# A change to a kernel

A Trainium2 kernel in raw Bass. Each change is traced through the code before it is run; then its result is given, and at the end why.

## The inputs

The reference program's inputs, by name, type and shape:

~~~text
L0_attn_x: float32 [4, 1024, 256]
L0_attn_Wc_down: float32 [256, 128]
L0_attn_Wq_up: float32 [128, 256]
L0_attn_Wkv_up: float32 [128, 32]
L0_attn_Wc_proj: float32 [256, 256]
L0_ffn_centroids: float32 [8, 256]
L0_ffn_ln_g: float32 [8, 256]
L0_ffn_ln_b: float32 [8, 256]
L0_ffn_W1: float32 [8, 256, 1024]
L0_ffn_b1: float32 [8, 1024]
L0_ffn_W2: float32 [8, 1024, 256]
L0_ffn_b2: float32 [8, 256]
~~~

## The kernel

This version passes the check below. Parts that the changes do not touch are left out, as marked.

~~~python
from contextlib import ExitStack
import concourse.bass as bass
import concourse.mybir as mybir
F32 = mybir.dt.float32
BF16 = mybir.dt.bfloat16
I32 = mybir.dt.int32
U32 = mybir.dt.uint32
ALU = mybir.AluOpType
ACT = mybir.ActivationFunctionType
AX = mybir.AxisListType.X
ds = bass.ds
P = 128
B, T, D = 4, 1024, 256
NTOK = B * T
NT = NTOK // P
# ... lines 16 to 58 left out
def misc_events(g, more):
    return [(n, s) for n, s in MISC[g] if more or n in ("o0", "p1", "o1") or (n == "m" and g < NG - 1)]
def misc_at(b, g, name, more):
    before = [n for k in range(g) for n, _ in misc_events(k, more)]
    before += [n for n, _ in misc_events(g, more)]
    k = len([n for kk in range(g) for n, _ in misc_events(kk, more)])
    return len(MISC_FIRST) + b * MISC_BATCH + before.index(name, k)
def past(eng, sem, n):
    if not isinstance(n, int) or n > 0:
        eng.wait_ge(sem, n)
def alone(eng, spare):
    eng.sem_inc(spare, 1)
# ... lines 71 to 94 left out
def attention(nc, eps, started, spare, x, Wc_down, Wq_up, Wkv_up, ident, identb, Y, W1s, w1_v, w1_in):
    with ExitStack() as ctx:
# ... lines 97 to 124 left out
        with ExitStack() as c2:
            sb2 = lambda name, shape, dt=F32: c2.enter_context(nc.sbuf_tensor(name, shape, dt))
            ps2 = lambda name, shape, dt=F32: c2.enter_context(nc.psum_tensor(name, shape, dt))
            sem2 = lambda name: c2.enter_context(nc.semaphore(name))
# ... lines 129 to 163 left out
            def _(pool):
# ... lines 165 to 168 left out
                for m in (ident, identb):
                    pool.affine_select(out=m[:, :], in_=m[:, :], compare_op=ALU.not_equal, fill=1.0, base=0,
                                       pattern=[[-1, P]], channel_multiplier=1).then_inc(s_id, 1)
                m = causal[:, NQ - P:NQ]
                pool.affine_select(out=m, in_=m, compare_op=ALU.is_ge, fill=LOWEST, base=0,
# ... lines 174 to 179 left out
            def _(dve):
                dve.memset(eps[:, :], EPS).then_inc(started, 1)
                with dve.Fori(0, N1 // 2) as t2:
# ... lines 183 to 199 left out
            def _(pe):
                pe.wait_ge(s_id, 6)
                pe.wait_ge(s_w, 48)
                with pe.Fori(0, N1) as t:
# ... lines 204 to 213 left out
            def _(act):
                act.wait_ge(started, 1)
                with act.Fori(0, N1) as t:
# ... lines 217 to 270 left out
        def loops(eng, body):
            with eng.Fori(0, B - 1) as b:
# ... lines 273 to 277 left out
        def _(pe):
# ... lines 279 to 300 left out
            def maxes(r, g, key, n):
                h, (i, c, w, _) = n // len(MAXES), MAXES[n % len(MAXES)]
                if n >= RB or not isinstance(r, int) or r:
# ... lines 304 to 326 left out
            def group(b, g, more):
# ... lines 328 to 330 left out
                take = after < NG or more
# ... lines 332 to 339 left out
                for s, (c, j, off) in enumerate(STEPS):
# ... lines 341 to 350 left out
                    for name, at in misc_events(g, more):
                        k = misc_at(b, g, name, more)
# ... lines 353 to 370 left out
                if g == NG - 1:
                    for s in range(len(STEPS) - LAG, len(STEPS)):
                        pv(n, s, False, True)
                    out_t(n, 1, misc_at(b, g, "o1", more))
# ... lines 375 to 391 left out
        def _(act):
            def piece(bn, name, k):
                act.wait_ge(misc_ready, k + 1)
                if not isinstance(bn, int) or bn:
# ... lines 396 to 398 left out
                if is_kv(name):
                    c = int(name[-1])
                    if not isinstance(bn, int) or bn:
# ... lines 402 to 410 left out
            def group(b, g, more):
                n = b * NG + g
                for s, (c, j, off) in enumerate(STEPS):
# ... lines 414 to 420 left out
                    for name, at in misc_events(g, more):
                        if name in PIECES and s == at:
                            piece(b + 1, name, misc_at(b, g, name, more))
# ... lines 424 to 441 left out
        def _(dve):
            def piece(bn, name, k, stage):
                if stage == 0:
# ... lines 445 to 447 left out
                    past(dve, part3, piece_no(bn, name))
# ... lines 449 to 451 left out
                else:
                    dve.wait_ge(resid, piece_no(bn, name) + 1)
                    dve.sem_inc(misc_free, 1)
            def values(bn, k, stage):
                if stage == 0:
                    dve.wait_ge(misc_ready, k + 1)
                    past(dve, kv_now, 2 * bn)
                    v = misc[:, 0:TB * 2 * HD].rearrange("p (j d) -> p j d", j=TB)
                    dve.tensor_copy(VN[:, :, 0:HD], v[:, :, HD:2 * HD]).then_inc(v_next, 1)
                else:
                    dve.wait_ge(v_next, bn + 1)
                    dve.sem_inc(misc_free, 1)
            def take_max(r, n, par):
# ... lines 465 to 467 left out
                if diag:
                    if n >= 2 or not isinstance(r, int) or r:
# ... lines 470 to 476 left out
            def neg_max(r, par, stage):
                if stage == 0:
                    dve.wait_ge(sm_done, NM * (r + 1))
                    past(dve, mt_ready, r)
# ... lines 481 to 494 left out
            def max_rows(r, g, k, stage):
# ... lines 496 to 500 left out
                else:
                    dve.wait_ge(mt_ready, r + 1)
                    dve.sem_inc(misc_free, 1)
# ... lines 504 to 520 left out
            def group(b, g, more):
                n = b * NG + g
                take = g + 2 < NG or more
                if g == 0:
                    keys_now(b)
                def use(name, stage):
                    k = misc_at(b, g, name, more)
# ... lines 528 to 535 left out
                have_m = g < NG - 1 or more
                done = 0
                for s in range(len(STEPS)):
                    count = MAX_OF[s] if take else 0
                    chain = NMS if have_m and s == 0 else 0
                    names = [name for name, at in misc_events(g, more) if at == s]
# ... lines 542 to 569 left out
        def _(pool):
            def piece(bn, name):
# ... lines 572 to 574 left out
                if not isinstance(bn, int) or bn:
# ... lines 576 to 578 left out
            def group(b, g, more):
                n = b * NG + g
                for s, (c, j, off) in enumerate(STEPS):
                    if s in DIAG:
# ... lines 583 to 585 left out
                        pool.affine_select(out=p, in_=p, compare_op=ALU.is_ge, fill=0.0, base=0,
                                           pattern=[[0, GH], [1, P]], channel_multiplier=-1).then_inc(masked, 1)
                    for name, at in misc_events(g, more):
# ... lines 589 to 594 left out
        def _(sp):
# ... lines 596 to 613 left out
            def group(b, g, more):
# ... lines 615 to 617 left out
                elif more:
                    send_max(n + 1, 0)
                if more:
# ... lines 621 to 637 left out
def route(nc, started, spare, x, Wc_proj, centroids, ident, eps, Y, W2s, w2_v, w2_in, x1_dram, IDX, EX):
    with ExitStack() as ctx:
# ... lines 640 to 642 left out
        QT = 4
        NQD = NT // QT
        CT = sb("CT", [P, DC, E])
        ef = sb("ef", [P, NT])
        with ExitStack() as c2:
            sb2 = lambda name, shape, dt=F32: c2.enter_context(nc.sbuf_tensor(name, shape, dt))
            sem2 = lambda name: c2.enter_context(nc.semaphore(name))
# ... lines 650 to 654 left out
            X = [sb2(f"XQ{k}", [P, QT, D]) for k in range(2)]
            XA = sb2("XA", [P, QT, D])
            XF = sb2("XF", [P, QT, D])
            XFT = sb2("XFT", [P, DC, QT * P])
            st = sb2("st2", [P, 2 * QT, 6])
            mv = sb2("mv2", [P, 2 * QT, 2])
            sd = sb2("sd2", [P, 2 * QT])
            rs = sb2("rs2", [P, 2 * QT])
            nt = [sb2(f"nt{k}", [P, 2 * QT]) for k in range(3)]
            m8 = sb2("m8", [P, QT, 8])
            i8 = sb2("i8", [P, QT, 8], U32)
            lg = sb2("lg", [P, QT, E])
            ytp = [ps2(f"ytp{c}", [P, QT * P]) for c in range(DC)]
            pj = ps2("pj", [P, QT, D])
            xtp = [ps2(f"xftp{c}", [P, QT * P]) for c in range(DC)]
            lgp = ps2("lgp", [P, QT * E])
            w_in = sem2("wp_in")
            c_ready = sem2("c_ready")
            c_copied = sem2("c_copied")
            x_in = [sem2(f"xq_in{k}") for k in range(2)]
            ys_ready = sem2("ys_ready")
            yt_ready = sem2("yt_ready")
            yt_copied = sem2("yt_copied")
            pj_ready = sem2("pj_ready")
            stats = sem2("stats2")
            aggr = sem2("aggr2")
            sd_ready = sem2("sd2_ready")
            root = sem2("root2")
            xa_ready = sem2("xa_ready")
            x1_ready = sem2("x1_ready")
            x1_out = [sem2(f"x1_out{k}") for k in range(2)]
            xf_ready = sem2("xf_ready")
            xft_ready = sem2("xft_ready")
            xft_copied = sem2("xft_copied")
            lg_ready = sem2("lg_ready")
            top = sem2("top")
            xv = x.rearrange("b (i p) d -> p (b i) d", p=P)
            x1v = x1_dram.rearrange("(i p) d -> p i d", p=P)
            ROOT = 5
            TOP = 2 * QT + 2
            block = c2.enter_context(nc.Block())
            @block.sync
            def _(sp):
                sp.dma_start(Wp[:, :, :], Wc_proj.rearrange("(c p) n -> p c n", p=P)).then_inc(w_in, 16)
                sp.dma_start(Cn[:, :], centroids[:, :]).then_inc(w_in, 16)
                for k in range(2):
                    sp.dma_start(X[k][:, :, :], xv[:, k * QT:(k + 1) * QT, :]).then_inc(x_in[k], 16)
                for t in range(NQD):
                    k = t % 2
                    sp.wait_ge(x1_ready, QT * (t + 1))
                    sp.dma_start(x1v[:, t * QT:(t + 1) * QT, :], X[k][:, :, :]).then_inc(x1_out[k], 16)
                    if t + 2 < NQD:
                        sp.wait_ge(x1_out[k], 16 * (t // 2 + 1))
                        sp.wait_ge(xf_ready, t + 1)
                        sp.dma_start(X[k][:, :, :], xv[:, (t + 2) * QT:(t + 3) * QT, :]).then_inc(x_in[k], 16)
                for k in range(2):
                    sp.wait_ge(x1_out[k], 16 * (NQD // 2))
                for e in range(E):
                    sp.dma_start(W2s[:, e, :].rearrange("p (c d) -> p c d", c=FC), w2_v[e]).then_inc(w2_in, 16)
            @block.gpsimd
            def _(pool):
                with pool.Fori(0, NQD // 2) as t2:
                    for k in range(2):
                        t = 2 * t2 + k
                        pool.wait_ge(x_in[k], 16 * (t2 + 1))
                        for i in range(QT):
                            pool.wait_ge(xa_ready, QT * t + i + 1)
                            pool.tensor_tensor(X[k][:, i, :], X[k][:, i, :], XA[:, i, :], ALU.add)\
                                .then_inc(x1_ready, 1)
            @block.tensor
            def _(pe):
                pe.wait_ge(w_in, 32)
                for c in range(DC):
                    last = pe.transpose(lgp[:, c * E:(c + 1) * E], Cn[:, c * P:(c + 1) * P], ident[0:E, 0:E])
                last.then_inc(c_ready, 1)
                def turn_y(t):
                    pe.wait_ge(ys_ready, t + 1)
                    for c in range(DC):
                        for i in range(QT):
                            last = pe.transpose(ytp[c][:, i * P:(i + 1) * P], YS[:, i, c * P:(c + 1) * P], ident[:, :])
# ... lines 735 to 742 stand in the diff
                    mm.then_inc(pj_ready, 1)
                def logits(t):
                    pe.wait_ge(xf_ready, t + 1)
                    for c in range(DC):
                        for i in range(QT):
# ... lines 748 to 754 stand in the diff
                                           start=c == 0, stop=c == DC - 1)
                    mm.then_inc(lg_ready, 1)
                turn_y(0)
                project(0)
# ... lines 759 to 771 stand in the diff
            def _(act):
                def ys(t):
                    past(act, yt_ready, t)
                    act.activation(YS[:, :, :].rearrange("p t d -> p (t d)"), Y[:, ds(t * (QT * D), QT * D)],
                                   ACT.Copy).then_inc(ys_ready, 1)
                def yt(t):
                    act.wait_ge(yt_ready, t + 1)
                    past(act, pj_ready, t)
                    for c in range(DC):
                        act.activation(YT[:, c, :], ytp[c][:, :], ACT.Copy).then_inc(yt_copied, 1)
                def xft(t):
                    act.wait_ge(xft_ready, t + 1)
                    past(act, lg_ready, t)
                    for c in range(DC):
                        act.activation(XFT[:, c, :], xtp[c][:, :], ACT.Copy).then_inc(xft_copied, 1)
# ... lines 787 to 817 stand in the diff
                        alone(dve, spare)
                        for i in range(QT):
                            dve.max(m8[:, i, :], lg[:, i, :]).then_inc(top, 1)
                    if stage == 2:
                        dve.wait_ge(top, base + 1 + QT)
                        alone(dve, spare)
                        for i in range(QT):
                            dve.max_index(i8[:, i, :], m8[:, i, :], lg[:, i, :]).then_inc(top, 1)
                    if stage == 3:
                        dve.wait_ge(top, base + 1 + 2 * QT)
                        dve.tensor_copy(ef[:, ds(t * QT, QT)], i8[:, :, 0]).then_inc(top, 1)
                def step(t, k, lo=0, hi=2 * QT, seen=True):
                    if hi > QT:
                        past(dve, xa_ready, QT * (t + 1))
                        past(dve, xf_ready, t)
                        for i in range(QT):
                            dve.wait_ge(x1_ready, QT * t + i + 1)
                            alone(dve, spare)
                            last = dve.bn_stats(st[:, QT + i, :], X[k][:, i, :])
                    if lo == 0:
                        dve.wait_ge(pj_ready, t + 2)
                        alone(dve, spare)
                        for i in range(QT):
                            last = dve.bn_stats(st[:, i, :], pj[:, i, :])
                    last.then_inc(stats, 1)
                    dve.wait_ge(stats, t + 2)
                    alone(dve, spare)
                    for i in range(lo, hi):
                        last = dve.bn_aggr(mv[:, i, :], st[:, i, :])
                    last.then_inc(aggr, 1)
                    if seen:
                        argmax(t - 1, 0)
                    n = ROOT * (t + 1)
                    dve.wait_ge(sd_ready, t + 2)
                    dve.reciprocal(rs[:, lo:hi], sd[:, lo:hi]).then_inc(root, 1)
                    if seen:
                        argmax(t - 1, 1)
                    dve.wait_ge(root, n + 1)
                    dve.scalar_tensor_tensor(out=nt[0][:, lo:hi], in0=mv[:, lo:hi, 1], scalar=EPS, in1=rs[:, lo:hi],
                                             op0=ALU.add, op1=ALU.mult).then_inc(root, 1)
                    if seen:
                        argmax(t - 1, 2)
                    dve.wait_ge(root, n + 2)
                    dve.tensor_tensor(nt[1][:, lo:hi], nt[0][:, lo:hi], rs[:, lo:hi], ALU.mult).then_inc(root, 1)
                    if seen:
                        argmax(t - 1, 3)
                    dve.wait_ge(root, n + 3)
                    dve.tensor_scalar(nt[2][:, lo:hi], nt[1][:, lo:hi], -0.5, 1.5, ALU.mult, ALU.add).then_inc(root, 1)
                    dve.wait_ge(root, n + 4)
                    dve.tensor_tensor(nt[0][:, lo:hi], nt[2][:, lo:hi], rs[:, lo:hi], ALU.mult).then_inc(root, 1)
                    dve.wait_ge(root, n + 5)
                    def apply(dst, src, j):
                        return dve.tensor_scalar(dst, src, mv[:, j, 0:1], nt[0][:, j:j + 1], ALU.subtract, ALU.mult)
                    if lo == 0:
                        for i in range(QT):
                            apply(XA[:, i, :], pj[:, i, :], i).then_inc(xa_ready, 1)
                    if hi > QT:
                        past(dve, xft_ready, t)
                        for i in range(QT):
                            last = apply(XF[:, i, :], X[k][:, i, :], QT + i)
                        last.then_inc(xf_ready, 1)
                step(-1, 1, hi=QT, seen=False)
                step(0, 0, seen=False)
                with dve.Fori(0, NQD // 2 - 1) as t2:
                    step(2 * t2 + 1, 1)
                    step(2 * t2 + 2, 0)
                step(NQD - 1, 1, lo=QT)
                for stage in range(4):
                    argmax(NQD - 1, stage)
        with ExitStack() as c3:
            sb3 = lambda name, shape, dt=F32: c3.enter_context(nc.sbuf_tensor(name, shape, dt))
            sem3 = lambda name: c3.enter_context(nc.semaphore(name))
            ps3 = lambda name, shape, dt=F32: c3.enter_context(nc.psum_tensor(name, shape, dt))
            below = sb3("below", [P, P], BF16)
            ones = sb3("ones", [P, P], BF16)
            ints = sb3("ints", [P, P], I32)
            intp = sb3("intp", [P, 1], I32)
            iota = sb3("iota", [P, P])
            part = sb3("part", [P, 1])
            OH = sb3("OH", [P, NT, E], BF16)
# ... lines 898 to 929 left out
            def _(pool):
# ... lines 931 to 933 left out
                pool.iota(ints[:, :], pattern=[[1, P]], base=0, channel_multiplier=0).then_inc(made, 1)
                pool.iota(intp[:, :], pattern=[[0, 1]], base=0, channel_multiplier=1).then_inc(made, 1)
                pool.wait_ge(made, 5)
                pool.affine_select(out=below[:, :], in_=below[:, :], compare_op=ALU.is_gt, fill=0.0, base=0,
# ... lines 938 to 1010 left out
def experts(nc, started, spare, ln_g, ln_b, b1, b2, ident, eps, Y, W1s, w1_in, W2s, w2_in, x1_dram, IDX, EX, out):
    with ExitStack() as ctx:
# ... lines 1013 to 1082 left out
        def _(pool):
            pool.memset(XG[:, :], 0.0).then_inc(zeroed, 1)
            pool.wait_ge(zeroed, 1)
            def gather(t):
                past(pool, x1_kept, t)
# ... lines 1088 to 1098 left out
            def scatter(t):
                past(pool, scattered, 16 * t)
# ... lines 1101 to 1116 left out
            with pool.Fori(1, NS - RING) as t:
# ... lines 1118 to 1121 left out
            with pool.Fori(NS - RING, NS) as t:
# ... lines 1123 to 1125 left out
        def _(pe):
# ... lines 1127 to 1134 left out
            def turn_x(t):
                pe.wait_ge(xn_ready, t + 1)
                past(pe, xnt_ready, DC * t)
# ... lines 1138 to 1140 left out
            def up(t):
                e = expert(pe, t)
                pe.wait_ge(xnt_ready, DC * (t + 1))
                past(pe, hs_ready, FH * t)
# ... lines 1145 to 1149 left out
            def turn_h(t):
                for k in range(2):
                    pe.wait_ge(hs_ready, FH * t + k + 1)
                    past(pe, relued, FC * (t - 1) + FC // 2 * (k + 1))
# ... lines 1154 to 1157 left out
            def down(t):
                e = expert(pe, t)
                past(pe, z0_ready, t)
# ... lines 1161 to 1165 left out
            def step(t, turn=True, more=True):
                turn_h(t)
                if turn:
                    turn_x(t + 2)
                if more:
                    up(t + 1)
                down(t)
# ... lines 1173 to 1175 left out
            step(0)
            with pe.Fori(1, NS - 2) as t:
                step(t)
            step(NS - 2, False)
            step(NS - 1, False, False)
        @block.scalar
        def _(act):
            act.wait_ge(par_ready, 1)
            def roots(t, lo, hi):
                act.wait_ge(aggr, t + AHEAD + 1)
                act.activation(sd[:, lo:hi], mv[:, lo:hi, 1], ACT.Sqrt, bias=eps[:, :]).then_inc(rooted, 1)
            def copy_h(t):
                past(act, ht_ready, 2 * t)
# ... lines 1189 to 1192 left out
            def relu(t):
                e = expert(act, t)
                past(act, y_ready, t)
# ... lines 1196 to 1201 left out
            def step(t, lo, hi, more=True):
                relu(t)
                roots(t, lo, hi)
                if more:
                    copy_h(t + 1)
            for t in range(-AHEAD, 0):
                roots(t, *norms_of(t))
            copy_h(0)
            step(0, *norms_of(0))
            with act.Fori(1, NS - AHEAD) as t:
                step(t, 0, 3)
            for t in range(NS - AHEAD, NS):
                step(t, *norms_of(t), t < NS - 1)
            roots(NS, *norms_of(NS))
        @block.vector
        def _(dve):
# ... lines 1218 to 1220 left out
            def affine(t):
                e = expert(dve, t)
                dve.wait_ge(xt_ready, t + 1)
                past(dve, h_ready, FH * t)
# ... lines 1225 to 1227 left out
            def step(t, lo, hi, turn=True):
                k = t + AHEAD
                a, b, c = t + AHEAD, t + AHEAD - 1, t - 1
                if lo == 0:
                    dve.wait_ge(x1_kept, a + 1)
                    past(dve, xf_ready, a)
                    alone(dve, spare)
                    last = dve.bn_stats(st[:, 0, :], ring(X1, a))
                if lo <= 1 < hi:
                    dve.wait_ge(xf_ready, b + 1)
                    past(dve, xn_ready, b)
                    alone(dve, spare)
                    last = dve.bn_stats(st[:, 1, :], ring(XF, b))
                if hi == 3:
# ... lines 1242 to 1245 left out
                    past(dve, on_ready, c)
# ... lines 1247 to 1253 left out
                for i in range(lo, hi):
# ... lines 1255 to 1257 left out
                dve.reciprocal(rs[:, lo:hi], sd[:, lo:hi]).then_inc(inverted, 1)
# ... lines 1259 to 1261 left out
                if hi == 3:
                    past(dve, o_ready, c)
                    apply(2, on[:, :], z1[:, :]).then_inc(on_ready, 1)
                if lo == 0:
                    apply(0, ring(XF, a), ring(X1, a)).then_inc(xf_ready, 1)
                if lo <= 1 < hi:
                    past(dve, xt_ready, b)
                    apply(1, XN[:, :], ring(XF, b)).then_inc(xn_ready, 1)
                if hi == 3:
                    dve.wait_ge(on_ready, c + 1)
                    past(dve, scattered, 16 * c)
# ... lines 1273 to 1275 left out
            for t in range(-AHEAD, 2):
                step(t, *norms_of(t), t + 2 >= 0)
            with dve.Fori(2, NS - AHEAD) as t:
                step(t, 0, 3)
            for t in range(NS - AHEAD, NS + 1):
                step(t, *norms_of(t), t + 2 < NS)
# ... lines 1282 to 1302 left out
~~~

## The check

Each version is built for the chip and then run in the instruction-level simulator with its race detector on. The run must end, and the outputs must be finite and agree with the reference within bounds. A version can fail by a data race, a semaphore race, a deadlock, NaN or inf, wrong values, a read of memory that it has not written, or a refusal by the build. The simulator fills memory that was never written with NaN and refuses most reads of bytes that still belong to an earlier tile. The race detector takes semaphore waits and drains, with what follows from them, as order. Queue order serves between TensorE's matmuls and transposes, except in the row-tile case below; on another engine it does not order a compute instruction's write after an earlier compute instruction's read, whatever the distance. It also counts as data races, when nothing orders them, two engines on one PSUM bank and 32-partition quadrant, reads included; two matmuls from different row tiles of one tiling mode into one bank and quadrant; and two Pool instructions in which different Q7 cores both read or both write the same 16 partitions, the cores being counted from each operand's start partition. A wait on an engine's compute instruction covers its earlier compute instructions. Most reads of SBUF or PSUM bytes last written under another tensor's name are refused, padding included.

## Change 1, to the kernel above

~~~diff
--- before.py
+++ after.py
@@ -735,8 +735,8 @@
                     last.then_inc(yt_ready, 1)
                 def project(t):
                     pe.wait_ge(yt_copied, DC * (t + 1))
-                    past(pe, xa_ready, QT * t)
                     for i in range(QT):
+                        past(pe, xa_ready, QT * (t - 1) + i + 1)
                         for c in range(DC):
                             mm = pe.matmul(pj[:, i, :], YT[:, c, i * P:(i + 1) * P], Wp[:, c, :],
                                            start=c == 0, stop=c == DC - 1)
@@ -748,7 +748,7 @@
                             last = pe.transpose(xtp[c][:, i * P:(i + 1) * P], XF[:, i, c * P:(c + 1) * P], ident[:, :])
                     last.then_inc(xft_ready, 1)
                     pe.wait_ge(xft_copied, DC * (t + 1))
-                    past(pe, top, TOP * (t - 1) + 1)
+                    pe.wait_ge(top, TOP * t + 1)
                     for i in range(QT):
                         for c in range(DC):
                             mm = pe.matmul(lgp[:, i * E:(i + 1) * E], XFT[:, c, i * P:(i + 1) * P], CT[:, c, :],
@@ -759,13 +759,13 @@
                 turn_y(1)
                 project(1)
                 turn_y(2)
-                project(2)
                 pe.wait_ge(c_copied, 1)
-                logits(0)
-                with pe.Fori(1, NQD - 2) as t:
-                    turn_y(t + 2)
+                with pe.Fori(0, NQD - 3) as t:
                     project(t + 2)
+                    turn_y(t + 3)
                     logits(t)
+                project(NQD - 1)
+                logits(NQD - 3)
                 logits(NQD - 2)
                 logits(NQD - 1)
             @block.scalar
@@ -787,31 +787,35 @@
                 def roots(t, lo, hi):
                     act.wait_ge(aggr, t + 2)
                     act.activation(sd[:, lo:hi], mv[:, lo:hi, 1], ACT.Sqrt, bias=eps[:, :]).then_inc(sd_ready, 1)
-                def step(t, more=True, lo=0):
-                    if more:
-                        ys(t + 2)
+                def step(t, lo=0):
+                    roots(t, lo, 2 * QT)
+                    if lo == 0 and (not isinstance(t, int) or t + 2 < NQD):
                         yt(t + 2)
-                    roots(t, lo, 2 * QT)
+                    if lo == 0 and (not isinstance(t, int) or t + 3 < NQD):
+                        ys(t + 3)
                     xft(t)
                 ys(0)
                 yt(0)
                 ys(1)
                 yt(1)
+                ys(2)
                 roots(-1, 0, QT)
                 step(0)
-                with act.Fori(1, NQD - 2) as t:
+                with act.Fori(1, NQD - 3) as t:
                     step(t)
-                step(NQD - 2, False)
-                step(NQD - 1, False, QT)
+                step(NQD - 3)
+                step(NQD - 2)
+                step(NQD - 1, QT)
             @block.vector
             def _(dve):
+                dve.sem_inc(top, 1)
                 dve.wait_ge(c_ready, 1)
                 dve.tensor_copy(CT[:, :, :].rearrange("p c e -> p (c e)"), lgp[:, 0:DC * E]).then_inc(c_copied, 1)
                 def argmax(t, stage):
-                    base = TOP * t
+                    base = TOP * t + 1
                     if stage == 0:
                         dve.wait_ge(lg_ready, t + 1)
-                        past(dve, top, base)
+                        dve.wait_ge(top, base)
                         dve.tensor_copy(lg[:, :, :].rearrange("p t e -> p (t e)"), lgp[:, :]).then_inc(top, 1)
                     if stage == 1:
                         dve.wait_ge(top, base + 1)
~~~

### Trace

1. Hunks in order.
- `project`: the single wait `past(pe, xa_ready, QT * t)` before the row loop becomes `past(pe, xa_ready, QT * (t - 1) + i + 1)` per row i. It touches PSUM `pj`, and `xa_ready`.
- `logits`: `past(pe, top, TOP * (t - 1) + 1)` becomes `pe.wait_ge(top, TOP * t + 1)`. It touches `lgp`, `top`.
- PE schedule: `project(t + 2)`, `turn_y(t + 3)`, `logits(t)` in `Fori(0, NQD - 3)`, then `project(NQD - 1)` and three `logits`.
- ACT schedule: `roots` first, then `yt(t + 2)`, `ys(t + 3)`, `xft(t)`; `ys(2)` is added to the prologue, and the loop and tail are renumbered.
- DVE: `dve.sem_inc(top, 1)` at the start, `base = TOP * t + 1`, and `dve.wait_ge(top, base)`.

2. Constants: NTOK = 4096, NT = 32, QT = 4, NQD = 8. TOP = 10. `DC` is D over 128, so 2, which agrees with `ytp` and with the two-half slices `c * P:(c + 1) * P` of D = 256.

3. Who produces `xa_ready`? DVE `step(t)` does `apply(XA[:, i, :], pj[:, i, :], i).then_inc(xa_ready, 1)` for i = 0..3, after `dve.wait_ge(pj_ready, t + 2)`. So `step(t)` consumes the result of `project(t + 1)`. `step(-1)` raises the count to 4, `step(0)` to 8, `step(1)` to 12. The result of `project(t - 1)` is fully read when `xa_ready` is 4t.

4. Row-level check of the new wait. Row i of `project(t)` waits for 4(t - 1) + i + 1, which is exactly the apply that read `pj[:, i, :]` of `project(t - 1)`. For t = 0 the numbers are -3..0 and `past` skips them, as it should. For t = 1 they are 1..4; for t = 2, 5..8; for t = 7, 25..28. The bytes of row i are therefore free when rewritten. The `bn_stats` reads of `pj` precede the applies on DVE and are covered, because a wait on an engine's compute instruction covers its earlier compute instructions. By bytes the hunk is sound.

5. Are rows also separate by bank? `pj = ps2("pj", [P, QT, D])` in fp32 makes a row 256 x 4 = 1024 bytes and the tensor 4096 bytes per partition. A bank is 2048 bytes. With a bank-aligned start, rows 0 and 1 share one bank and rows 2 and 3 the next. A start shifted by 1 KiB would instead put rows 1 and 2 together, so some neighbouring pair shares a bank either way. All 128 partitions are written and read, so all four quadrants coincide.

6. Trip t = 1 by hand. DVE in `step(-1)` finishes apply 0 and `xa_ready` becomes 1. PE, in `project(1)` with `yt_copied` at 4, passes the i = 0 wait and issues the matmul into `pj[:, 0, :]`, bank 0. DVE's apply 1 reads `pj[:, 1, :]`, also bank 0, and on PE its increment to 2 is first awaited by row 1 of `project(1)`. Is there another path that puts apply 1 before that matmul? The other wait in `project(1)` is `pe.wait_ge(yt_copied, DC * (t + 1))`. ACT's `yt(1)` waits for `yt_ready` 2 and `pj_ready` 1, and comes before `roots(-1)` in the ACT queue. `step(-1)` cannot reach its applies before `roots(-1)` has supplied `sd_ready` 1. So `yt(1)` gives no order after the applies. The suspicion stands.

7. Trip t = 2 and a middle trip. `yt(2)` now follows `roots(0)`, which waits for `aggr` 2. That aggregation lies before the applies of `step(0)` on DVE, so `yt_copied` 6 says nothing about applies reaching 6..8. Row 0 of `project(2)` waits only for 5, while apply 1 (count 6) reads bank 0. The same pattern holds at t = 5: row 0 waits for 17, and the apply that gives 18 reads the shared bank. Rows 2 and 3 repeat it in the second bank: row 2 waits for 19 while the apply giving 20 is open. The Trainium skill's page on PSUM says to guard by bank and quadrant rather than by address, because a TensorE write together with a VectorE access collides even at disjoint columns. The old `QT * t` wait supplied that guard by holding all rows until the last apply.

8. Does the reverse direction add anything? `mm.then_inc(pj_ready, 1)` still sits after all four rows, and `step` waits for `pj_ready` t + 2 before `bn_stats`, so new data is read only after the whole group.

9. `top`. The start value from `sem_inc` is 1. Each `argmax` adds 1 + 4 + 4 + 1 = 10. `argmax(0)` has base 1, `argmax(7)` base 71. `logits(0)` waits for 1, met by the `sem_inc` alone, since the first copy of `argmax(0)` needs `lg_ready` 1. `logits(1)` waits for 11, the end of `argmax(0)`; its copy out of `lgp` was at 2, so `lgp` is free. `logits(7)` waits for 71, given by `argmax(6)` inside `step(7)`. The DVE stages wait at base + 1, base + 5 and base + 9, each reached only by its own predecessors. The counts agree.

10. Could the stronger `top` wait deadlock? `logits(1)` needs `argmax(0)`, which runs in `step(1)` after `lg_ready` 1 and before the `XF` apply that `logits(1)` also needs. `argmax(6, 0)` needs `lg_ready` 7 from `logits(6)`, earlier on PE than `logits(7)`. No cycle appears.

11. PE and ACT schedules. PE runs `project(2)`..`project(6)` and `turn_y(3)`..`turn_y(7)` in the loop, then `project(7)`. Each `turn_y(t)` follows `project(t - 1)`, whose wait `DC * t` frees `ytp`. ACT's `ys(2)` waits for `yt_ready` 2, given by `turn_y(1)`, which comes before `project(1)`; so `roots(-1)` is not blocked by the applies it feeds. `step(4)` makes `yt(6)` and `ys(7)`, `step(5)` makes `yt(7)` only, and `step(6)` and `step(7)` make neither. `YS` and `YT` rewrites stay behind `yt_ready` and `pj_ready`. At the first trip, `project(2)` needs `yt(2)` and `step(0)`'s applies, and neither needs `logits(0)`. The order runs.

12. Weighing: the counting, the rotation and the `top` offset appear consistent. The per-row wait leaves a PE matmul and a DVE read unordered in one bank and all quadrants, starting at `project(1)` against `step(-1)`. This rests on missing order rather than lucky timing, and the apply follows its predecessor immediately on DVE. The forecast is a data race on the `pj` bank, with nothing printed that would fail earlier.

Verdict before the run: it fails with a data race (chance of passing: 4 in 100).

### Result

The version failed with a data race.

~~~text
PsumBankConflict: PSUM bank conflict (core 0): PE WRITE(pj) and the earlier DVE READ(pj) both use PSUM bank 2, partitions 0-31, and nothing orders them: the earlier instruction is DVE instruction #1597 and engine PE is only synchronized with DVE instructions through #1596.
Prior Instruction I-15060 : DVE TensorScalarPtr out=[dt.float32@XA_set+256:[[1024, 128], [1, 256]]] in=[dt.float32@pj_set+256:[[1024, 128], [1, 256]], dt.float32@mv2_set+2:[[16, 128], [1, 1]], dt.float32@nt0_set+1:[[8, 128], [1, 1]]] op0=AluOpType.subtract reverse0=False op1=AluOpType.mult reverse1=False apply_transpose=False is_tensor_scalar_addr=False is_scalar_tensor_tensor=False is_tensor_tensor_scan=False negate_second_output=False  update:S[xa_ready]++1
Current Instruction I-14766 :  PE Matmult wait:S[xa_ready]>=1 out=[dt.float32@pj_set:[[1024, 128], [1, 256]]] in=[dt.float32@Wp_set:[[512, 128], [1, 256]], dt.float32@YT_set:[[1024, 128], [1, 128]]] start_tensor_calc=True stop_tensor_calc=False tile_size=(128, 128) tile_position=(0, 0) 
~~~

## Trying a fix

Steps 5 to 7 found it. `PE Matmult wait:S[xa_ready]>=1` is row 0 of `project(1)`; the prior `TensorScalarPtr` reads `pj_set+256`, row 1, as DVE #1597, while PE is ordered only through #1596. Both use bank 2, so each row's wait must cover both rows of its bank.

~~~diff
--- before.py
+++ after.py
@@ -737,5 +737,5 @@
                     pe.wait_ge(yt_copied, DC * (t + 1))
                     for i in range(QT):
-                        past(pe, xa_ready, QT * (t - 1) + i + 1)
+                        past(pe, xa_ready, QT * (t - 1) + 2 * (i // 2) + 2)
                         for c in range(DC):
                             mm = pe.matmul(pj[:, i, :], YT[:, c, i * P:(i + 1) * P], Wp[:, c, :],
~~~

Rows 0 and 1 now wait for 4(t - 1) + 2, rows 2 and 3 for 4t, so both applies on a bank end before PE writes it. The other bank may still be read, which is allowed. The row 3 count is unchanged, so no new deadlock arises. At t = 0 every count is at most 0 and is skipped. The remaining risk is a fault hidden behind this one in the rotated schedule or the offset of `top`; recounting their waits shows none. Chance of passing: 92 in 100.

The patched version passed the check.

The pass confirms that, for this check, waiting for both rows of a bank orders `project` behind the applies of `step`, and that the rotation and the `top` offset hold in that run; the patched version was not run on a chip. The patch cures the fault. It raises only the waits of rows 0 and 2 and gives up the start of a row while its neighbour is still read. No other printed place needs mending.

## Why change 1 failed

The deciding rule is that two engines may not be in one PSUM bank and quadrant at once, even at disjoint columns. The PSUM page of the Trainium skill states it, and the check enforces it. Before the change, `past(pe, xa_ready, QT * t)` held every row until the last apply.

A chip is exposed too: the page reports `PSUM_COLLISION` and wrong data for the reader when the accesses overlap. The next apply follows directly on DVE, so overlap is likely; not run.

The trace in hindsight. The forecast of the trace was right. Step 5 (two rows per bank) with step 6 (the wait that stops one apply short) decided it. Step 6 is false in "`pj[:, 0, :]`, bank 0": the message gives bank 2. Step 7 repeats the slip in "apply 1 (count 6) reads bank 0". Step 5 left the start of `pj` open; the write at `pj_set` and the read at `pj_set+256` meeting in one bank settles that rows 0 and 1 pair up. The pass of the patched version agrees, for this check, with steps 9 to 11 on the `top` offset and the PE and ACT rotation. No second fault showed.

To carry over. When one wait before a PSUM rewrite is split into per-row waits, work out how many rows share a 2 KiB bank, and require each wait to cover the last access, read or write, by another engine to that bank in the quadrants that are rewritten, not just to the row.
